# Start a batch's self-attention while the previous batch's cross-attention runs, and stop holding matmul PSUM tiles across scheduling steps

A Trainium2 kernel in Tile, reviewed for correctness before it was run.

## The reference

~~~python
import numpy as np
import jax
import jax.numpy as jnp
def _softmax(x, axis=-1):
    return jax.nn.softmax(x, axis=axis)
def _gelu(x):
    return jax.nn.gelu(x, approximate=True)
def _silu(x):
    return jax.nn.silu(x)
def _sigmoid(x):
    return jax.nn.sigmoid(x)
def _layernorm(x, axis=-1, eps=1e-05):
    m = jnp.mean(x, axis=axis, keepdims=True)
    v = jnp.var(x, axis=axis, keepdims=True)
    return (x - m) / jnp.sqrt(v + eps)
def _scatter_add(tgt, idx, src, axis=0):
    return tgt.at[idx].add(src)
def _segment_sum(src, seg, n):
    return jax.ops.segment_sum(src, seg, n)
kernel_name = 'mk_decoder_postln_d1_seqx_r4_fb9617'
def setup_inputs(seed: int=0):
    np.random.seed(seed)
    _w = jnp.asarray
    def _rec_inputs():
        import jax
        import jax.numpy as jnp
        _rk = jax.random.key(seed)
        x = -0.0002928 + 1 * jax.random.normal(jax.random.fold_in(_rk, 1), (8, 256, 512), jnp.float32)
        _lenS = 256 - jax.random.randint(jax.random.fold_in(_rk, 7), (8,), 0, max(1, 256 // 4) + 1, jnp.int32)
        _lenS2 = 256 - jax.random.randint(jax.random.fold_in(_rk, 8), (8,), 0, max(1, 256 // 4) + 1, jnp.int32)
        _ctx_2048P = jax.random.normal(jax.random.fold_in(_rk, 11), (8, 16, 512), jnp.float32)
        _ctx_2048c = jax.random.dirichlet(jax.random.fold_in(_rk, 511), 0.3 * jnp.ones((16,), jnp.float32), (8, 256))
        _ctx_2048t = jnp.einsum('bsk,bkd->bsd', _ctx_2048c, _ctx_2048P)
        _ctx_2048t = _ctx_2048t * jax.lax.rsqrt(jnp.mean(jnp.square(_ctx_2048t)) + 1e-12) * 0.953939
        ctx_2048 = -1.39393e-06 + 0.999914 * (_ctx_2048t + 0.3 * jax.random.normal(jax.random.fold_in(_rk, 611), (8, 256, 512), jnp.float32))
        return (x, ctx_2048)
    x, ctx_2048 = _rec_inputs()
    def _L0_attn_setup():
        import jax, jax.numpy as jnp
        import numpy as np
        NUM_HEADS = 16
        CHUNK = 128
        def _bitlinear(x, w, b):
            w_scale = jnp.maximum(jnp.mean(jnp.abs(w)), 1e-05)
            w_norm = w / w_scale
            w_q = jax.lax.stop_gradient(jnp.sign(w_norm) - w_norm) + w_norm
            x_scale = jnp.maximum(jnp.max(jnp.abs(x), axis=-1, keepdims=True), 1e-05)
            x_norm = x / x_scale * 127.0
            x_q = jax.lax.stop_gradient(jnp.round(x_norm) - x_norm) + x_norm
            return jnp.einsum('...i,oi->...o', x_q, w_q) * (x_scale * w_scale / 127.0) + b
        def _rmsnorm(x, w, eps=1e-06):
            return x * jax.lax.rsqrt(jnp.mean(x * x, axis=-1, keepdims=True) + eps) * w
        key = jax.random.key(seed)
        ks = jax.random.split(key, 8)
        B, N, C = (2, 1024, 512)
        def w(k, shape):
            return jax.random.normal(k, shape, jnp.float32) * 0.02
        return {'x': jax.random.normal(ks[0], (B, N, C), jnp.float32), 'qkv_w': w(ks[1], (3 * C, C)), 'qkv_b': w(ks[2], (3 * C,)), 'gate_w': w(ks[3], (C, C)), 'gate_b': w(ks[4], (C,)), 'proj_w': w(ks[5], (C, C)), 'proj_b': w(ks[6], (C,)), 'norm_w': jnp.ones((C,), jnp.float32)}
    _L0_attn_all = _L0_attn_setup()
    _L0_attn_in = {k: v for k, v in _L0_attn_all.items() if k in ('qkv_w', 'qkv_b', 'gate_w', 'gate_b', 'proj_w', 'proj_b', 'norm_w')}
    del _L0_attn_all
    def _L0_xattn_setup():
        import jax, jax.numpy as jnp
        import numpy as np
        HID = 512
        H = 32
        HK = 8
        G = H // HK
        D = HID // H
        T = 256
        W_ATT = 64
        W_SSM = 64
        def _heads(x, n):
            B, Tt, _ = x.shape
            return x.reshape(B, Tt, n, D).transpose(0, 2, 1, 3)
        def _attend(q, k, v):
            pos = jnp.arange(T)
            rel = pos[None, :] - pos[:, None]
            slopes = jnp.power(2.0, -8.0 * jnp.arange(H, dtype=jnp.float32) / H)
            alibi = slopes[:, None, None] * rel.astype(jnp.float32)
            bias = jnp.concatenate([alibi, alibi], axis=-1)
            delta = -rel
            ssm_mask = (delta >= 0) & (delta < W_SSM)
            att_mask = (delta >= 0) & (delta < W_ATT)
            mask = jnp.concatenate([ssm_mask, att_mask], axis=-1)
            scores = jnp.einsum('bhqd,bhkd->bhqk', q, k) / np.sqrt(D).astype(np.float32)
            scores = scores + bias[None]
            scores = jnp.where(mask[None, None], scores, -jnp.inf)
            wei = jax.nn.softmax(scores, axis=-1)
            return jnp.einsum('bhqk,bhkd->bhqd', wei, v)
        key = jax.random.key(seed)
        ks = jax.random.split(key, 8)
        s = lambda fan_in: 1.0 / np.sqrt(fan_in)
        return {'hidden_states': jax.random.normal(ks[0], (2, T, HID), jnp.float32), 'ssm_states': jax.random.normal(ks[1], (2, T, HID), jnp.float32), 'Wq': jax.random.normal(ks[2], (2 * HID, HID), jnp.float32) * s(2 * HID), 'Wk': jax.random.normal(ks[3], (HID, HK * D), jnp.float32) * s(HID), 'Wv': jax.random.normal(ks[4], (HID, HK * D), jnp.float32) * s(HID), 'Wsk': jax.random.normal(ks[5], (HID, HK * D), jnp.float32) * s(HID), 'Wsv': jax.random.normal(ks[6], (HID, HK * D), jnp.float32) * s(HID), 'Wo': jax.random.normal(ks[7], (HID, HID), jnp.float32) * s(HID)}
    _L0_xattn_all = _L0_xattn_setup()
    _L0_xattn_in = {k: v for k, v in _L0_xattn_all.items() if k in ('Wq', 'Wk', 'Wv', 'Wsk', 'Wsv', 'Wo')}
    del _L0_xattn_all
    def _L0_ffn_setup():
        import jax, jax.numpy as jnp
        import numpy as np
        B, S, D_IN, D_OUT, E, R = (4, 512, 512, 512, 8, 16)
        SCALING = 32.0 / 16.0
        key = jax.random.key(seed)
        ks = jax.random.split(key, 7)
        return {'x': jax.random.normal(ks[0], (B, S, D_IN), jnp.float32), 'base_w': jax.random.normal(ks[1], (D_OUT, D_IN), jnp.float32) * 0.02, 'base_b': jax.random.normal(ks[2], (D_OUT,), jnp.float32) * 0.02, 'router_w': jax.random.normal(ks[3], (E, D_IN), jnp.float32) * 0.02, 'router_b': jax.random.normal(ks[4], (E,), jnp.float32) * 0.02, 'lora_A': jax.random.normal(ks[5], (E, D_IN, R), jnp.float32) * 0.02, 'lora_B': jax.random.normal(ks[6], (E, R, D_OUT), jnp.float32) * 0.02}
    _L0_ffn_all = _L0_ffn_setup()
    _L0_ffn_in = {k: v for k, v in _L0_ffn_all.items() if k in ('base_w', 'base_b', 'router_w', 'router_b', 'lora_A', 'lora_B')}
    del _L0_ffn_all
    return {'x': x, 'ctx_2048': ctx_2048, 'L0_attn_qkv_w': _L0_attn_in['qkv_w'], 'L0_attn_qkv_b': _L0_attn_in['qkv_b'], 'L0_attn_gate_w': _L0_attn_in['gate_w'], 'L0_attn_gate_b': _L0_attn_in['gate_b'], 'L0_attn_proj_w': _L0_attn_in['proj_w'], 'L0_attn_proj_b': _L0_attn_in['proj_b'], 'L0_attn_norm_w': _L0_attn_in['norm_w'], 'L0_xattn_Wq': _L0_xattn_in['Wq'], 'L0_xattn_Wk': _L0_xattn_in['Wk'], 'L0_xattn_Wv': _L0_xattn_in['Wv'], 'L0_xattn_Wsk': _L0_xattn_in['Wsk'], 'L0_xattn_Wsv': _L0_xattn_in['Wsv'], 'L0_xattn_Wo': _L0_xattn_in['Wo'], 'L0_ffn_base_w': _L0_ffn_in['base_w'], 'L0_ffn_base_b': _L0_ffn_in['base_b'], 'L0_ffn_router_w': _L0_ffn_in['router_w'], 'L0_ffn_router_b': _L0_ffn_in['router_b'], 'L0_ffn_lora_A': _L0_ffn_in['lora_A'], 'L0_ffn_lora_B': _L0_ffn_in['lora_B']}
def reference(x, ctx_2048, L0_attn_qkv_w, L0_attn_qkv_b, L0_attn_gate_w, L0_attn_gate_b, L0_attn_proj_w, L0_attn_proj_b, L0_attn_norm_w, L0_xattn_Wq, L0_xattn_Wk, L0_xattn_Wv, L0_xattn_Wsk, L0_xattn_Wsv, L0_xattn_Wo, L0_ffn_base_w, L0_ffn_base_b, L0_ffn_router_w, L0_ffn_router_b, L0_ffn_lora_A, L0_ffn_lora_B):
    import jax
    import jax.numpy as jnp
    def _L0_attn_ref(x, qkv_w, qkv_b, gate_w, gate_b, proj_w, proj_b, norm_w):
        import jax, jax.numpy as jnp
        import numpy as np
        NUM_HEADS = 16
        CHUNK = 128
        def _bitlinear(x, w, b):
            w_scale = jnp.maximum(jnp.mean(jnp.abs(w)), 1e-05)
            w_norm = w / w_scale
            w_q = jax.lax.stop_gradient(jnp.sign(w_norm) - w_norm) + w_norm
            x_scale = jnp.maximum(jnp.max(jnp.abs(x), axis=-1, keepdims=True), 1e-05)
            x_norm = x / x_scale * 127.0
            x_q = jax.lax.stop_gradient(jnp.round(x_norm) - x_norm) + x_norm
            return jnp.einsum('...i,oi->...o', x_q, w_q) * (x_scale * w_scale / 127.0) + b
        def _rmsnorm(x, w, eps=1e-06):
            return x * jax.lax.rsqrt(jnp.mean(x * x, axis=-1, keepdims=True) + eps) * w
        B, N, C = x.shape
        H, L = (NUM_HEADS, CHUNK)
        D = C // H
        scale = D ** (-0.5)
        qkv = _bitlinear(x, qkv_w, qkv_b).reshape(B, N, 3, H, D)
        q, k, v = (qkv[:, :, 0], qkv[:, :, 1], qkv[:, :, 2])
        g = jax.nn.sigmoid(_bitlinear(x, gate_w, gate_b)).reshape(B, N, H, D)
        nc = N // L
        def chunks(t):
            return t.reshape(B, nc, L, H, D).transpose(1, 0, 2, 3, 4)
        qc, kc, vc, gc = map(chunks, (q, k, v, g))
        def step(kv_state, inp):
            qi, ki, vi, gi = inp
            attn = jax.nn.softmax(jnp.einsum('blhd,blgd->blhg', qi, ki) * scale, axis=-1)
            local = jnp.einsum('blhg,blgd->blhd', attn, vi)
            recur = jnp.einsum('blhd,bhde->blhe', qi, kv_state)
            decay = jnp.mean(gi, axis=1)[..., None]
            kv_update = jnp.einsum('blhd,blhe->bhde', ki, vi)
            return (kv_state * decay + kv_update, local + recur)
        kv0 = jnp.zeros((B, H, D, D), x.dtype)
        _, out = jax.lax.scan(step, kv0, (qc, kc, vc, gc))
        out = out.transpose(1, 0, 2, 3, 4).reshape(B, N, C)
        return _bitlinear(_rmsnorm(out, norm_w), proj_w, proj_b)
    def _L0_xattn_ref(hidden_states, ssm_states, Wq, Wk, Wv, Wsk, Wsv, Wo):
        import jax, jax.numpy as jnp
        import numpy as np
        HID = 512
        H = 32
        HK = 8
        G = H // HK
        D = HID // H
        T = 256
        W_ATT = 64
        W_SSM = 64
        def _heads(x, n):
            B, Tt, _ = x.shape
            return x.reshape(B, Tt, n, D).transpose(0, 2, 1, 3)
        def _attend(q, k, v):
            pos = jnp.arange(T)
            rel = pos[None, :] - pos[:, None]
            slopes = jnp.power(2.0, -8.0 * jnp.arange(H, dtype=jnp.float32) / H)
            alibi = slopes[:, None, None] * rel.astype(jnp.float32)
            bias = jnp.concatenate([alibi, alibi], axis=-1)
            delta = -rel
            ssm_mask = (delta >= 0) & (delta < W_SSM)
            att_mask = (delta >= 0) & (delta < W_ATT)
            mask = jnp.concatenate([ssm_mask, att_mask], axis=-1)
            scores = jnp.einsum('bhqd,bhkd->bhqk', q, k) / np.sqrt(D).astype(np.float32)
            scores = scores + bias[None]
            scores = jnp.where(mask[None, None], scores, -jnp.inf)
            wei = jax.nn.softmax(scores, axis=-1)
            return jnp.einsum('bhqk,bhkd->bhqd', wei, v)
        B = hidden_states.shape[0]
        q = _heads(jnp.concatenate([ssm_states, hidden_states], axis=-1) @ Wq, H)
        k = _heads(hidden_states @ Wk, HK)
        v = _heads(hidden_states @ Wv, HK)
        ssm_k = _heads(ssm_states @ Wsk, HK)
        ssm_v = _heads(ssm_states @ Wsv, HK)
        rep = lambda x: jnp.repeat(x, G, axis=1)
        kcat = jnp.concatenate([rep(ssm_k), rep(k)], axis=2)
        vcat = jnp.concatenate([rep(ssm_v), rep(v)], axis=2)
        o = _attend(q, kcat, vcat)
        o = o.transpose(0, 2, 1, 3).reshape(B, T, HID)
        return o @ Wo
    def _L0_ffn_ref(x, base_w, base_b, router_w, router_b, lora_A, lora_B):
        import jax, jax.numpy as jnp
        import numpy as np
        B, S, D_IN, D_OUT, E, R = (4, 512, 512, 512, 8, 16)
        SCALING = 32.0 / 16.0
        b, s, d_in = x.shape
        n = b * s
        e = lora_A.shape[0]
        d_out = lora_B.shape[-1]
        result = jnp.einsum('bsd,od->bso', x, base_w) + base_b
        logits = jnp.einsum('bsd,ed->bse', x, router_w) + router_b
        probs = jax.nn.softmax(logits.astype(jnp.float32), axis=-1)
        top_vals, top_idx = jax.lax.top_k(probs, 2)
        top_vals = top_vals / jnp.sum(top_vals, axis=-1, keepdims=True)
        top_vals = top_vals.astype(x.dtype)
        flat_idx = top_idx.reshape(n, 2)
        flat_val = top_vals.reshape(n, 2)
        gate = jnp.zeros((n, e), x.dtype).at[jnp.arange(n)[:, None], flat_idx].set(flat_val)
        xf = x.reshape(n, d_in)
        mid = jnp.einsum('nd,edr->ner', xf, lora_A)
        mid = mid * gate[:, :, None]
        lora_out = jnp.einsum('ner,erd->nd', mid, lora_B)
        return result + SCALING * lora_out.reshape(b, s, d_out)
    x = _layernorm(x + _L0_attn_ref(x, L0_attn_qkv_w, L0_attn_qkv_b, L0_attn_gate_w, L0_attn_gate_b, L0_attn_proj_w, L0_attn_proj_b, L0_attn_norm_w), axis=-1)
    x = _layernorm(x + _L0_xattn_ref(x, ctx_2048, L0_xattn_Wq, L0_xattn_Wk, L0_xattn_Wv, L0_xattn_Wsk, L0_xattn_Wsv, L0_xattn_Wo), axis=-1)
    x = _layernorm(x + _L0_ffn_ref(x, L0_ffn_base_w, L0_ffn_base_b, L0_ffn_router_w, L0_ffn_router_b, L0_ffn_lora_A, L0_ffn_lora_B), axis=-1)
    return x
_drawn_inputs = setup_inputs
def setup_inputs(seed=0):
    import zlib
    import numpy as np
    out = dict(_drawn_inputs(seed))
    spreads = {'L0_attn_norm_w': (1.0, 0.2)}
    factors = {'L0_attn_proj_b': 2.808, 'L0_ffn_base_b': 3.17, 'L0_ffn_router_b': 6.094}
    for name, (base, spread) in spreads.items():
        noise = np.random.default_rng([zlib.crc32(name.encode()), seed]).standard_normal(out[name].shape)
        drawn = base * np.exp(spread * noise) if base else spread * noise
        out[name] = jnp.asarray(drawn.astype(out[name].dtype))
    for name, factor in factors.items():
        out[name] = (out[name] * factor).astype(out[name].dtype)
    return out
~~~

## The kernel before

This version passed the check below.

~~~python
from contextlib import ExitStack
import concourse.bass as bass
import concourse.tile as tile
from concourse import mybir
from concourse.masks import make_identity
from concourse._compat import with_exitstack
F32 = mybir.dt.float32
BF16 = mybir.dt.bfloat16
U32 = mybir.dt.uint32
AF = mybir.ActivationFunctionType
ALU = mybir.AluOpType
AX = mybir.AxisListType
P = 128
C = 512
KC = C // P
H1, D1 = 16, 32
H2, HK, G2, D2, W2 = 32, 8, 4, 16, 64
NKB = 4
E, R = 8, 16
SCALING = 32.0 / 16.0
LN_EPS = 1e-5
RMS_EPS = 1e-6
ROUND = 1.5 * 2.0**23
MASKED = -1e30
@with_exitstack
def decoder_kernel(
    ctx: ExitStack,
    tc: tile.TileContext,
    x: bass.AP,
    ctxT: bass.AP,
    qkv_wT: bass.AP,
    qkv_b: bass.AP,
    proj_wT: bass.AP,
    proj_b: bass.AP,
    norm_w: bass.AP,
    wq: bass.AP,
    wk: bass.AP,
    wv: bass.AP,
    wsk: bass.AP,
    wsv: bass.AP,
    wo: bass.AP,
    base_wT: bass.AP,
    base_b: bass.AP,
    mid_w: bass.AP,
    router_b: bass.AP,
    lora_b: bass.AP,
    out: bass.AP,
):
    nc = tc.nc
    B, T, _ = x.shape
    NT = T // P
    const = ctx.enter_context(tc.tile_pool(name="const", bufs=1))
    psum = ctx.enter_context(tc.tile_pool(name="psum", bufs=2, space=bass.MemoryType.PSUM))
    def mm_tile(name):
        return psum.tile([P, C], F32, tag="mm", name=name, bufs=2)
    def tr_tile(name, dt=F32):
        return psum.tile([P, KC, P], dt, tag="mm", name=name, bufs=2)
    def sc_tile(name):
        return psum.tile([P, 2, C], F32, tag="sc", name=name, bufs=2)
    def mm(out, left, right, **how):
        tc.keep_in_program_order(nc.tensor.matmul(out, left, right, **how))
    def tr(out, src, by):
        tc.keep_in_program_order(nc.tensor.transpose(out, src, by))
    ident = const.tile([P, P], F32, name="ident")
    make_identity(nc, ident)
    ident_h = const.tile([P, P], BF16, name="ident_h")
    nc.vector.tensor_copy(ident_h, ident)
    ones = const.tile([P, P], F32, name="ones")
    nc.vector.memset(ones, 1.0)
    neg_half = const.tile([P, 1], F32, name="neg_half")
    nc.vector.memset(neg_half, -0.5)
    def row_tile(src, n, name):
        t = const.tile([P, n], F32, name=name)
        nc.scalar.dma_start(t, src.to_broadcast([P, n]))
        return t
    wqkv = const.tile([P, KC, 3 * C], BF16, name="wqkv")
    wproj = const.tile([P, KC, C], BF16, name="wproj")
    def bit_weights(pool, src, dst, name):
        n = src.shape[1] // C
        sums = const.tile([P, n], F32, name=f"{name}_sums")
        for i in range(n):
            w = pool.tile([P, KC, C], F32, tag="stage", name=f"{name}_{i}")
            nc.sync.dma_start(
                w, src[:, i * C : (i + 1) * C].rearrange("(k p) o -> p k o", p=P)
            )
            nc.vector.tensor_reduce(
                sums[:, i : i + 1], w, AX.XY, ALU.add, apply_absolute_value=True
            )
            nc.scalar.activation(dst[:, :, i * C : (i + 1) * C], w, AF.Sign)
        total = mm_tile(f"{name}_total")
        for i in range(n):
            mm(total[:, 0:1], ones, sums[:, i : i + 1], start=(i == 0), stop=(i == n - 1))
        scale = const.tile([P, 1], F32, name=f"{name}_scale")
        nc.vector.tensor_scalar(
            scale, total[:, 0:1], 1.0 / (src.shape[0] * src.shape[1]), 1e-5, ALU.mult, ALU.max
        )
        nc.vector.tensor_scalar(scale, scale, 1.0 / 127.0, None, ALU.mult)
        return scale
    xin = ctx.enter_context(tc.tile_pool(name="xin", bufs=2))
    x_tiles, c_tiles = {}, {}
    def load_x(b):
        x_tiles[b] = xin.tile([P, NT, C], F32, tag="x", name=f"x_{b}")
        nc.sync.dma_start(x_tiles[b], x[b].rearrange("(c p) d -> p c d", p=P))
    def load_ctx(b):
        c_tiles[b] = xin.tile([P, KC, T], F32, tag="ctx", name=f"ctx_{b}", bufs=1)
        nc.sync.dma_start(
            c_tiles[b], ctxT[:, b * T : (b + 1) * T].rearrange("(k p) t -> p k t", p=P)
        )
    load_x(0)
    load_ctx(0)
    load_x(1)
    with tc.tile_pool(name="stage", bufs=2) as stage:
        qkv_scale = bit_weights(stage, qkv_wT, wqkv, "qkv")
        proj_scale = bit_weights(stage, proj_wT, wproj, "proj")
    qkv_bias = row_tile(qkv_b, 3 * C, "qkv_bias")
    proj_bias = row_tile(proj_b, C, "proj_bias")
    norm_row = row_tile(norm_w, C, "norm_row")
    def load_w(src, name):
        k, n = src.shape[0] // P, src.shape[1]
        t = const.tile([P, k, n], F32, name=name)
        nc.scalar.dma_start(t, src.rearrange("(k p) n -> p k n", p=P))
        return t
    wq_sb = load_w(wq, "wq_sb")
    wk_sb, wv_sb = load_w(wk, "wk_sb"), load_w(wv, "wv_sb")
    wsk_sb, wsv_sb = load_w(wsk, "wsk_sb"), load_w(wsv, "wsv_sb")
    wo_sb = load_w(wo, "wo_sb")
    base_sb = load_w(base_wT, "base_sb")
    mid_sb = load_w(mid_w, "mid_sb")
    lora_sb = const.tile([P, C], F32, name="lora_sb")
    nc.scalar.dma_start(lora_sb, lora_b)
    base_bias = row_tile(base_b, C, "base_bias")
    router_bias = row_tile(router_b, E, "router_bias")
    experts = const.tile([P, E], F32, name="experts")
    nc.gpsimd.iota(
        experts, [[1, E]], base=0, channel_multiplier=0, allow_small_or_imprecise_dtypes=True
    )
    parity = const.tile([P, 2], F32, name="parity")
    nc.vector.tensor_reduce(
        parity, ident.rearrange("p (g s d) -> p s g d", s=2, d=D2), AX.XY, ALU.add
    )
    slope_row = const.tile([1, H2], F32, name="slope_row")
    for gp in range(2):
        for kv in range(HK):
            for g2 in range(2):
                i = (gp * HK + kv) * 2 + g2
                h = kv * G2 + 2 * gp + g2
                nc.any.memset(slope_row[:, i : i + 1], 2.0 ** (-8.0 * h / H2))
    slope = const.tile([H2, 1], F32, name="slope")
    nc.sync.dma_start(slope, slope_row)
    def split3(parts, src, scratch, sign=1.0):
        nc.scalar.activation(parts[0], src, AF.Copy, scale=sign)
        nc.vector.scalar_tensor_tensor(
            scratch, src, sign, parts[0], ALU.mult, ALU.subtract
        )
        nc.gpsimd.tensor_copy(parts[1], scratch)
        nc.gpsimd.tensor_tensor(parts[2], scratch, parts[1], ALU.subtract)
    qb_rows = W2 + 6
    q_left = const.tile([qb_rows, P], BF16, name="q_left")
    nc.vector.memset(q_left, 0.0)
    for g2 in range(2):
        nc.vector.tensor_copy(q_left[0:W2, g2 * W2 : (g2 + 1) * W2], ident[0:W2, 0:W2])
        cols = q_left[W2:qb_rows, g2 * W2 : (g2 + 1) * W2]
        nc.gpsimd.memset(cols, 1.0)
        if g2 == 0:
            nc.gpsimd.affine_select(
                cols, cols, [[0, W2]], ALU.is_ge, 0.0, base=2, channel_multiplier=-1
            )
        else:
            nc.gpsimd.affine_select(
                cols, cols, [[0, W2]], ALU.is_ge, 0.0, base=-3, channel_multiplier=1
            )
    q_right = const.tile([qb_rows, 2, 4, 2, 2, P], BF16, name="q_right")
    q_mask = q_right[0:W2].rearrange("q a r p j (s k) -> q (a r p) j s k", s=2)
    nc.gpsimd.memset(q_mask, 0.0)
    nc.gpsimd.affine_select(
        q_mask,
        q_mask,
        [[0, 16], [W2, 2], [0, 2], [1, W2]],
        ALU.is_ge,
        MASKED,
        base=-1,
        channel_multiplier=-1,
    )
    nc.gpsimd.affine_select(
        q_mask,
        q_mask,
        [[0, 16], [-W2, 2], [0, 2], [-1, W2]],
        ALU.is_ge,
        MASKED,
        base=W2,
        channel_multiplier=1,
    )
    with tc.tile_pool(name="alibi", bufs=1) as alibi:
        keys = alibi.tile([H2, 2, 2, W2], F32, name="keys")
        nc.gpsimd.iota(
            keys,
            [[W2, 2], [0, 2], [1, W2]],
            base=0,
            channel_multiplier=0,
            allow_small_or_imprecise_dtypes=True,
        )
        nc.vector.tensor_scalar(keys, keys, slope, None, ALU.mult)
        parts = alibi.tile([H2, 3, 2, 2, W2], BF16, name="key_parts")
        rest = alibi.tile([H2, 2, 2, W2], F32, name="key_rest")
        split3([parts[:, i] for i in range(3)], keys, rest)
        for g2 in range(2):
            for i in range(3):
                row = W2 + 3 * g2 + i
                nc.sync.dma_start(
                    q_right[row : row + 1].rearrange("o a r p j k -> o (a r p) (j k)"),
                    parts[g2:H2:2, i].rearrange("h j s k -> h (j s k)"),
                )
        k_rows = 99
        k_left = const.tile([k_rows, P], BF16, name="k_left")
        for s in range(2):
            nc.vector.tensor_copy(k_left[0:W2, s * W2 : (s + 1) * W2], ident[0:W2, 0:W2])
        nc.vector.memset(k_left[W2 : W2 + 32], 1.0)
        nc.gpsimd.iota(
            k_left[96:k_rows],
            [[0, 2], [1, W2]],
            base=0,
            channel_multiplier=0,
            allow_small_or_imprecise_dtypes=True,
        )
        k_rights = [
            const.tile([k_rows, 2, H2, W2], BF16, name=f"k_right_{i}") for i in range(2)
        ]
        first = k_rights[0]
        nc.gpsimd.memset(first[0:W2], 0.0)
        nc.gpsimd.affine_select(
            first[0:W2, 0],
            first[0:W2, 0],
            [[0, H2], [1, W2]],
            ALU.is_ge,
            MASKED,
            base=0,
            channel_multiplier=-1,
        )
        nc.gpsimd.affine_select(
            first[0:W2, 1],
            first[0:W2, 1],
            [[0, H2], [-1, W2]],
            ALU.is_ge,
            MASKED,
            base=-1,
            channel_multiplier=1,
        )
        nc.vector.memset(first[W2 : W2 + 32], 0.0)
        for times, rows, halves in ((1.0, 96, (0, 1)), (float(W2), 67, (0,))):
            wide = alibi.tile([H2, W2], F32, tag="wide", name=f"wide_{rows}")
            nc.vector.memset(wide, times)
            nc.vector.tensor_scalar(wide, wide, slope, None, ALU.mult)
            wparts = alibi.tile([H2, 3, W2], BF16, tag="wparts", name=f"wparts_{rows}")
            wrest = alibi.tile([H2, W2], F32, tag="wrest", name=f"wrest_{rows}")
            split3([wparts[:, i] for i in range(3)], wide, wrest)
            for i in range(3):
                for half in halves:
                    nc.sync.dma_start(first[rows + i : rows + i + 1, half], wparts[:, i])
        for other_right in k_rights[1:]:
            nc.sync.dma_start(other_right, first)
    vk = const.tile([P, NKB, 2, 4, 2, D2], F32, name="values")
    nc.gpsimd.memset(vk, 0.0)
    one_rows = const.tile([P, 2, 2, D2], F32, name="one_rows")
    nc.vector.memset(one_rows, 0.0)
    for p in range(2):
        nc.vector.memset(one_rows[:, p, p], 1.0)
    same = const.tile([P, P], BF16, name="same")
    nc.gpsimd.memset(same, 1.0)
    other = const.tile([P, C], BF16, name="other")
    nc.gpsimd.memset(other, 0.0)
    for r in range(4):
        for t, fill, pattern in (
            (same, 0.0, [[1, 8], [0, H1]]),
            (other, MASKED, [[0, 4], [1, 8], [0, H1]]),
        ):
            rows = t[32 * r : 32 * r + 32]
            nc.gpsimd.affine_select(
                rows,
                rows,
                pattern,
                ALU.is_equal,
                fill,
                base=0,
                channel_multiplier=-1,
            )
    same_k = const.tile([P, P], BF16, name="same_k")
    nc.gpsimd.tensor_copy(same_k, same)
    ones_h = const.tile([4, P], BF16, name="ones_h")
    nc.vector.memset(ones_h, 1.0)
    for k in range(3):
        nc.sync.dma_start(same_k[8 + k : P : 32], ones_h)
    other_ks = [const.tile([P, C], BF16, name=f"other_k_{i}") for i in range(2)]
    for other_k in other_ks:
        nc.gpsimd.tensor_copy(other_k, other)
    state = const.tile([P, KC, P], F32, name="state")
    nc.gpsimd.memset(state, 0.0)
    work = ctx.enter_context(tc.tile_pool(name="work", bufs=2))
    small = ctx.enter_context(tc.tile_pool(name="small", bufs=4))
    def inv_sqrt(dst, src, mul, add, name):
        t = small.tile([P, 1], F32, tag="var", name=f"{name}_v")
        nc.gpsimd.tensor_scalar(t, src, mul, add, ALU.mult, ALU.add)
        nc.gpsimd.tensor_tensor(dst, t, neg_half, ALU.pow)
    def layer_norm(z, name):
        stats = small.tile([P, 6], F32, tag="stats", name=f"{name}_st")
        nc.vector.bn_stats(stats, z)
        mv = small.tile([P, 2], F32, tag="mv", name=f"{name}_mv")
        nc.vector.bn_aggr(mv, stats)
        rstd = small.tile([P, 1], F32, tag="rstd", name=f"{name}_r")
        inv_sqrt(rstd, mv[:, 1:2], 1.0, LN_EPS, name)
        nc.vector.tensor_scalar(z, z, mv[:, 0:1], rstd, ALU.subtract, ALU.mult)
    def quantize(src, scaled, w_scale, name):
        amax = small.tile([P, 1], F32, tag="amax", name=f"{name}_a")
        nc.vector.tensor_reduce(amax, src, AX.X, ALU.max, apply_absolute_value=True)
        nc.vector.tensor_scalar(amax, amax, 1e-5, None, ALU.max)
        inv = small.tile([P, 1], F32, tag="inv", name=f"{name}_i")
        nc.vector.reciprocal(inv, amax)
        oscale = small.tile([P, 1], F32, tag="oscale", name=f"{name}_s")
        nc.vector.tensor_scalar(oscale, amax, w_scale, None, ALU.mult)
        nc.vector.tensor_scalar(scaled, src, inv, 127.0, ALU.mult, ALU.mult)
        q = work.tile([P, C], BF16, tag="quant", name=f"{name}_q")
        nc.vector.tensor_scalar(q, scaled, ROUND, ROUND, ALU.add, ALU.subtract)
        return q, oscale
    def transpose_rows(dst, src, name):
        tp = tr_tile(name, src.dtype)
        by = ident_h if src.dtype == BF16 else ident
        for k in range(KC):
            tr(tp[:, k, :], src[:, k * P : (k + 1) * P], by)
        nc.scalar.copy(dst, tp)
    done = set()
    def step(length, wait=0.0, banks=(), after=None):
        return length, wait, banks, after
    def weave(threads):
        clock, pairs, turn = 0.0, [0.0, 0.0], 0
        threads = [[thread, next(thread), 0.0] for thread in threads]
        while threads:
            best = None
            for t in threads:
                (length, wait, banks, after), since = t[1:]
                if after is not None and after not in done:
                    continue
                start = max(
                    clock, since + wait, *(pairs[(turn + i) % 2] for i in range(len(banks)))
                )
                if best is None or start < best[0]:
                    best = start, t
            start, t = best
            length, _, banks, _ = t[1]
            clock = start + length
            for drain in banks:
                pairs[turn] = clock + drain
                turn = 1 - turn
            t[1] = next(t[0], None)
            t[2] = clock
            if t[1] is None:
                threads.remove(t)
    x1s, x2s = {}, {}
    def attention(b, c):
        n = f"a{b}_{c}"
        if c:
            yield step(0.0, after=("a_av", b, c - 1))
        elif b:
            yield step(0.0, after=("x", b - 1))
        xc = x_tiles[b][:, c, :]
        q, oscale = quantize(
            xc, work.tile([P, C], F32, tag="xn", name=f"{n}_n", bufs=1), qkv_scale, n
        )
        yield step(0.3, 3.0)
        xqT = work.tile([P, KC, P], BF16, tag="quantT", name=f"{n}_qT")
        transpose_rows(xqT, q, f"{n}_qp")
        yield step(2.7, 1.0)
        qkv = work.tile([P, 3, H1, D1], F32, tag="qkv", name=f"{n}_qkv", bufs=1)
        for i in range(3):
            ps = mm_tile(f"{n}_qkv{i}")
            for kc in range(KC):
                mm(
                    ps,
                    xqT[:, kc, :],
                    wqkv[:, kc, i * C : (i + 1) * C],
                    start=(kc == 0),
                    stop=(kc == KC - 1),
                )
            nc.vector.scalar_tensor_tensor(
                qkv[:, i].rearrange("p h d -> p (h d)"),
                ps,
                oscale,
                qkv_bias[:, i * C : (i + 1) * C],
                ALU.mult,
                ALU.add,
            )
        vg = work.tile([P, 4, 4, D1], F32, tag="vg", name=f"{n}_vg", bufs=1)
        for r in range(4):
            for t in range(4):
                at = 32 * r + 8 * t
                nc.sync.dma_start(vg[:, r, t, :], qkv[at : at + 8, 2])
        qkT = work.tile([P, 2, 32 * H1], F32, tag="qkT", name=f"{n}_qkT", bufs=1)
        for i in range(2):
            nc.vector.transpose(qkT[:, i].rearrange("p (l h) -> p h l", h=H1), qkv[:, i])
        def scores(left, right, of, with_, name):
            pair = [sc_tile(f"{name}{rp}") for rp in range(2)]
            banks = [pair[r // 2][:, r % 2] for r in range(4)]
            rows = [slice(32 * r, 32 * r + 32) for r in range(4)]
            for r in range(4):
                mm(banks[r], left[rows[r]], right[rows[r]], start=True, stop=False)
            for t in range(4):
                cols = slice(t * P, (t + 1) * P)
                for r in range(4):
                    mm(
                        banks[r][:, cols],
                        qkT[rows[r], of, cols],
                        qkT[rows[r], with_, cols],
                        start=False,
                        stop=(t == 3),
                    )
            return pair
        yield step(1.5, 4.0, banks=(1.3, 2.5))
        top = small.tile([P, 4, 4], F32, tag="top", name=f"{n}_top")
        for rp, sc in enumerate(scores(same, other, 0, 1, f"{n}_sc")):
            nc.vector.tensor_reduce(
                top[:, 2 * rp : 2 * rp + 2],
                sc.rearrange("p r (t m) -> p r t m", m=P),
                AX.X,
                ALU.max,
            )
        yield step(0.3, 3.0)
        tp = mm_tile(f"{n}_topT")
        mm(tp[0:16, 0:P], top.rearrange("p r t -> p (r t)"), ident, start=True, stop=True)
        parts = small.tile([16, 3, P], BF16, tag="tparts", name=f"{n}_tparts", bufs=2)
        rest = small.tile([16, P], F32, tag="trest", name=f"{n}_trest", bufs=1)
        split3([parts[:, k] for k in range(3)], tp[0:16, 0:P], rest, -1.0)
        other_k = other_ks[c % 2]
        for k in range(3):
            nc.sync.dma_start(other_k[8 + k : P : 32], parts[:, k])
        qc, kc_, vc = (qkv[:, i].rearrange("p h d -> p (h d)") for i in range(3))
        if c == 0:
            yield step(0.9)
            kv = mm_tile(f"{n}_kv").rearrange("p (j e) -> p j e", e=P)
            for j in range(KC):
                cols = slice(j * P, (j + 1) * P)
                mm(kv[:, j, :], kc_[:, cols], vc[:, cols], start=True, stop=True)
            for r in range(4):
                rows = slice(32 * r, 32 * r + 32)
                nc.scalar.copy(state[rows, :, rows], kv[rows, :, rows])
            yield step(1.5, 4.0, banks=(1.2, 2.3))
        else:
            yield step(0.5)
            qT = work.tile([P, KC, P], F32, tag="qT", name=f"{n}_qT", bufs=1)
            transpose_rows(qT, qc, f"{n}_qTp")
            yield step(1.5, 4.4, banks=(1.2, 2.3))
        prs = []
        for rp, sc in enumerate(scores(same_k, other_k, 1, 0, f"{n}_st")):
            pr = work.tile([P, 2, C], F32, tag="pr", name=f"{n}_pr{rp}")
            nc.scalar.activation(pr, sc, AF.Exp, scale=D1**-0.5)
            prs.append(pr)
        yield step(2.1, 2.6, banks=(1.8,))
        avs = sc_tile(f"{n}_avs")
        for t in range(4):
            cols = slice(t * P, (t + 1) * P)
            for r in range(4):
                mm(
                    avs[32 * r : 32 * r + 32, 0, cols],
                    vg[:, r, t, :],
                    prs[r // 2][:, r % 2, cols],
                    start=True,
                    stop=True,
                )
        for r in range(4):
            mm(
                avs[32 * r : 32 * r + 32, 1],
                ones[:, 0:32],
                prs[r // 2][:, r % 2],
                start=True,
                stop=True,
            )
        o = work.tile([P, H1, D1], F32, tag="o", name=f"{n}_o", bufs=1)
        of = o.rearrange("p h d -> p (h d)")
        nc.vector.transpose(o, avs[:, 0].rearrange("p (l h) -> p h l", h=H1))
        rsum = work.tile([P, H1, D1], F32, tag="xn", name=f"{n}_rsum", bufs=1)
        nc.vector.transpose(rsum, avs[:, 1].rearrange("p (l h) -> p h l", h=H1))
        rs = small.tile([P, H1, 1], F32, tag="rs", name=f"{n}_rs", bufs=2)
        nc.vector.reciprocal(rs, rsum[:, :, 0:1])
        nc.vector.tensor_tensor(o, o, rs.to_broadcast([P, H1, D1]), ALU.mult)
        if c:
            yield step(0.9, 0.5)
            rec = mm_tile(f"{n}_rec").rearrange("p (j e) -> p j e", e=P)
            for j in range(KC):
                mm(rec[:, j, :], qT[:, j, :], state[:, j, :], start=True, stop=True)
            nc.vector.tensor_tensor(of, rec.rearrange("p j e -> p (j e)"), of, ALU.add)
        xn = work.tile([P, C], F32, tag="xn", name=f"{n}_xn", bufs=1)
        ss = small.tile([P, 1], F32, tag="ss", name=f"{n}_ss")
        nc.scalar.activation(xn, of, AF.Square, accum_out=ss)
        rms = small.tile([P, 1], F32, tag="rms", name=f"{n}_rms")
        inv_sqrt(rms, ss, 1.0 / C, RMS_EPS, f"{n}_rms")
        nc.vector.scalar_tensor_tensor(xn, of, rms, norm_row, ALU.mult, ALU.mult)
        q, pscale = quantize(xn, xn, proj_scale, f"{n}_p")
        if c == 0:
            x1s[b] = work.tile([P, NT, C], F32, tag="x1", name=f"x1_{b}")
        z = x1s[b][:, c, :]
        nc.gpsimd.tensor_tensor(z, xc, proj_bias, ALU.add)
        done.add(("a_av", b, c))
        yield step(0.3, 8.0)
        oqT = work.tile([P, KC, P], BF16, tag="quantT", name=f"{n}_pqT")
        transpose_rows(oqT, q, f"{n}_pqp")
        yield step(0.9, 1.0)
        ps = mm_tile(f"{n}_proj")
        for kc in range(KC):
            mm(ps, oqT[:, kc, :], wproj[:, kc, :], start=(kc == 0), stop=(kc == KC - 1))
        nc.vector.scalar_tensor_tensor(z, ps, pscale, z, ALU.mult, ALU.add)
        layer_norm(z, f"{n}_ln")
        if c and b + 2 < B:
            load_x(b + 2)
        done.add(("a", b, c))
    def cross_attention(b):
        n = f"c{b}"
        if b:
            yield step(0.0, after=("x_t", b - 1))
        ct = c_tiles[b]
        xT = work.tile([P, KC, T], F32, tag="xT", name=f"{n}_xT", bufs=1)
        for c in range(NT):
            yield step(0.5, 4.0 if b == 0 else 0.0, after=("a", b, c))
            transpose_rows(xT[:, :, c * P : (c + 1) * P], x1s[b][:, c, :], f"{n}_xTp{c}")
        x1 = x1s.pop(b)
        yield step(3.5, 0.8)
        kT = work.tile([P, 2, NKB, 2, W2], F32, tag="k2T", name=f"{n}_kT", bufs=1)
        ps = mm_tile(f"{n}_k").rearrange("p (s t) -> p s t", t=T)
        for s, (w, src) in enumerate(((wsk_sb, ct), (wk_sb, xT))):
            for kc in range(KC):
                mm(ps[:, s, :], w[:, kc, :], src[:, kc, :], start=(kc == 0), stop=(kc == KC - 1))
        for par in range(2):
            nc.vector.tensor_scalar(
                kT[:, par],
                ps.rearrange("p s (j k) -> p j s k", k=W2),
                parity[:, par : par + 1],
                None,
                ALU.mult,
            )
        qT = work.tile([P, NKB, G2, W2], F32, tag="q2T", name=f"{n}_qT", bufs=1)
        for gp in range(G2 // 2):
            for gi in range(2):
                yield step(3.5)
                g = 2 * gp + gi
                if gi == 0:
                    ps = mm_tile(f"{n}_q{gp}").rearrange("p (g t) -> p g t", t=T)
                for kc in range(2 * KC):
                    mm(
                        ps[:, gi, :],
                        wq_sb[:, kc, g * P : (g + 1) * P],
                        (ct if kc < KC else xT)[:, kc % KC, :],
                        start=(kc == 0),
                        stop=(kc == 2 * KC - 1),
                    )
            nc.scalar.activation(
                qT[:, :, 2 * gp : 2 * gp + 2, :].rearrange("p i g q -> p g i q"),
                ps.rearrange("p g (i q) -> p g i q", q=W2),
                AF.Copy,
                scale=D2**-0.5,
            )
        yield step(4.5, after=("x", b - 1) if b else None)
        ps = mm_tile(f"{n}_v").rearrange("p (j f) -> p j f", f=P)
        for j in range(NKB):
            for s, (w, src) in enumerate(((wsv_sb, ct), (wv_sb, xT))):
                for kc in range(KC):
                    mm(
                        ps[s * W2 : (s + 1) * W2, j, :],
                        src[:, kc, j * W2 : (j + 1) * W2],
                        w[:, kc, :],
                        start=(kc == 0),
                        stop=(kc == KC - 1),
                    )
        for p in range(2):
            nc.scalar.copy(
                vk[:, :, p, :, p, :],
                ps.rearrange("k j (r p d) -> k j r p d", p=2, d=D2)[:, :, :, p, :],
            )
        if b + 1 < B:
            load_ctx(b + 1)
        def put(half_of, parts, which):
            for at in range(2):
                i = 2 * half_of + at
                for j, half in ((i, 0), (i - 1, 1)):
                    if j >= 0 and which(j):
                        for k in range(3):
                            row = k_rights[j % 2][W2 + k : W2 + k + 1, half]
                            nc.sync.dma_start(row, parts[16 * at : 16 * at + 16, k])
        mx = small.tile([P, NKB, 2, HK], F32, tag="mx", name=f"{n}_mx", bufs=2)
        later = None
        def maxima(half_of):
            tp = mm_tile(f"{n}_mxT{half_of}")
            mm(
                tp[0:32, 0:P],
                mx[:, 2 * half_of : 2 * half_of + 2].rearrange("p i g k -> p (i g k)"),
                ident,
                start=True,
                stop=True,
            )
            parts = small.tile([32, 3, P], BF16, tag="parts", name=f"{n}_parts{half_of}", bufs=2)
            rest = small.tile([32, P], F32, tag="rest", name=f"{n}_rest{half_of}", bufs=1)
            split3([parts[:, k] for k in range(3)], tp[0:32, 0:P], rest, -1.0)
            put(half_of, parts, lambda j: j < 2)
            return parts
        for i in range(NKB):
            j0, nk = (i - 1, 4 * W2) if i else (0, 2 * W2)
            for gp in range(2):
                yield step(2.0 if i else 1.2, 1.0 if i + gp == 0 else 0.0, banks=(1.2, 2.3))
                scs = [sc_tile(f"{n}_s{i}{gp}{rp}") for rp in range(2)]
                banks = [
                    scs[r // 2][:, r % 2, 0 : 2 * nk].rearrange("p (a k) -> p a k", k=nk)
                    for r in range(4)
                ]
                for r in range(4):
                    mm(
                        banks[r],
                        q_left,
                        q_right[:, gp, r].rearrange("q p j k -> q p (j k)")[:, :, 4 * W2 - nk :],
                        start=True,
                        stop=False,
                    )
                for r in range(4):
                    rows = slice(32 * r, 32 * r + 32)
                    mm(
                        banks[r],
                        qT[rows, i, 2 * gp : 2 * gp + 2, :].rearrange("k g q -> k (g q)"),
                        kT[rows, :, j0 : i + 1].rearrange("k p j s t -> k p (j s t)"),
                        start=False,
                        stop=True,
                    )
                for rp, sc in enumerate(scs):
                    nc.vector.tensor_reduce(
                        mx[:, i, gp, 4 * rp : 4 * rp + 4].rearrange("p (r a) -> p r a", r=2),
                        sc[:, :, 0 : 2 * nk].rearrange("p r (a k) -> p r a k", a=2),
                        AX.X,
                        ALU.max,
                    )
                if i == 2 and gp == 0:
                    yield step(0.3)
                    maxima(0)
        yield step(0.3, 2.8)
        later = maxima(1)
        avs, ready = {}, []
        def gather(j, p, prs):
            for half in range(2 if j < NKB - 1 else 1):
                if p == 0 and (half or j == 0):
                    avs[j + half] = psum.tile([P, C], F32, tag="av", name=f"{n}_av{j + half}")
                for what in range(2):
                    for r in range(4):
                        mm(
                            avs[j + half][32 * r : 32 * r + 32, what * 256 : (what + 1) * 256],
                            (one_rows[:, p] if what else vk[:, j, p, r]).rearrange(
                                "k p d -> k (p d)"
                            ),
                            prs[r // 2][:, r % 2, half * 256 : half * 256 + 256],
                            start=(p == what == 0 and (half == 1 or j == 0)),
                            stop=(p == what == 1 and half == 0),
                            skip_group_check=True,
                        )
        def average(j):
            av = avs.pop(j)
            rs = work.tile([P, G2, W2], F32, tag="rs2", name=f"{n}_rs{j}", bufs=1)
            nc.vector.reciprocal(rs, av[:, 256:512].rearrange("p (g q) -> p g q", q=W2))
            nc.vector.tensor_tensor(
                oTs[j // 2][:, :, j % 2, :],
                av[:, 0:256].rearrange("p (g q) -> p g q", q=W2),
                rs,
                ALU.mult,
            )
        def project(qb):
            oT = oTs.pop(qb)
            ps = mm_tile(f"{n}_wo{qb}")
            for g in range(G2):
                mm(
                    ps,
                    oT[:, g].rearrange("k i q -> k (i q)"),
                    wo_sb[:, g, :],
                    start=(g == 0),
                    stop=(g == G2 - 1),
                )
            z = x2s[b][:, qb, :]
            nc.vector.tensor_tensor(z, ps, x1[:, qb, :], ALU.add)
            layer_norm(z, f"{n}_ln{qb}")
            done.add(("x", b, qb))
        oTs = {}
        waiting = None
        x2s[b] = work.tile([P, NT, C], F32, tag="x2", name=f"x2_{b}", bufs=1)
        for j in range(NKB):
            nb = 2 if j < NKB - 1 else 1
            for p in range(2):
                yield step(
                    1.0 + nb / 2, 4.5 if j + p == 0 else 0.0, banks=(0.5 + nb / 3, 1.0 + 2 * nb / 3)
                )
                scs = [sc_tile(f"{n}_t{j}{p}{rp}") for rp in range(2)]
                banks = [scs[r // 2][:, r % 2, 0 : nb * 256] for r in range(4)]
                right = k_rights[j % 2].rearrange("k i (a v e) q -> k i a v (e q)", a=2, e=2)
                for r in range(4):
                    mm(
                        banks[r].rearrange("p (i a e) -> p i a e", i=nb, a=2),
                        k_left,
                        right[:, 0:nb, :, 2 * r + p, :],
                        start=True,
                        stop=False,
                    )
                for r in range(4):
                    rows = slice(32 * r, 32 * r + 32)
                    mm(
                        banks[r],
                        kT[rows, p, j].rearrange("k s t -> k (s t)"),
                        qT[rows, j : j + nb].rearrange("k i g q -> k (i g q)"),
                        start=False,
                        stop=True,
                    )
                prs = []
                for rp, sc in enumerate(scs):
                    pr = work.tile([P, 2, C], F32, tag="pr2", name=f"{n}_pr{j}{p}{rp}", bufs=5)
                    nc.scalar.activation(
                        pr[:, :, 0 : nb * 256], sc[:, :, 0 : nb * 256], AF.Exp
                    )
                    prs.append(pr)
                if waiting:
                    yield step(1.8)
                    gather(*waiting)
                    wj, wp, _ = waiting
                    if wp:
                        if wj % 2 == 0:
                            oTs[wj // 2] = work.tile(
                                [P, G2, 2, W2], F32, tag="oT", name=f"{n}_oT{wj // 2}", bufs=1
                            )
                        average(wj)
                waiting = j, p, prs
                if p and j < 2:
                    put(1, later, lambda at: at == j + 2)
            if j == 2:
                yield step(3.5, 1.0, after=("f", b - 1) if b else None)
                project(0)
        done.add(("x_t", b))
        yield step(0.9, 1.3)
        gather(*waiting)
        average(NKB - 1)
        done.add(("x", b))
        yield step(3.5, 3.5)
        project(1)
    def feed_forward(b, c):
        n = f"f{b}_{c}"
        yield step(0.0, after=("x", b, c))
        if c:
            yield step(0.0, after=("f_y", b, 0))
        xc = x2s[b][:, c, :]
        yield step(0.5, 4.0)
        xT = work.tile([P, KC, P], F32, tag="x2T", name=f"{n}_xT", bufs=1)
        transpose_rows(xT, xc, f"{n}_xTp")
        nc.gpsimd.tensor_tensor(xc, xc, base_bias, ALU.add)
        yield step(1.0, 0.8)
        mid = mm_tile(f"{n}_mid")
        for kc in range(KC):
            mm(
                mid[:, 0 : P + E],
                xT[:, kc, :],
                mid_sb[:, kc, :],
                start=(kc == 0),
                stop=(kc == KC - 1),
            )
        lg = small.tile([P, E], F32, tag="lg", name=f"{n}_lg")
        nc.vector.tensor_tensor(lg, mid[:, P : P + E], router_bias, ALU.add)
        ntop = small.tile([P, 1], F32, tag="ntop", name=f"{n}_nt")
        nc.vector.tensor_reduce(ntop, lg, AX.X, ALU.max, negate=True)
        nc.scalar.activation(lg, lg, AF.Exp, bias=ntop)
        best = small.tile([P, 8], F32, tag="best", name=f"{n}_b")
        nc.vector.max(best, lg)
        which = small.tile([P, 8], U32, tag="which", name=f"{n}_w")
        nc.vector.max_index(which, best, lg)
        whichf = small.tile([P, 2], F32, tag="whichf", name=f"{n}_wf")
        nc.vector.tensor_copy(whichf, which[:, 0:2])
        den = small.tile([P, 1], F32, tag="den", name=f"{n}_d")
        nc.vector.tensor_tensor(den, best[:, 0:1], best[:, 1:2], ALU.add)
        nc.vector.reciprocal(den, den)
        wts = small.tile([P, 2], F32, tag="wts", name=f"{n}_wt")
        nc.vector.tensor_scalar(wts, best[:, 0:2], den, SCALING, ALU.mult, ALU.mult)
        gate = small.tile([P, E], F32, tag="gate", name=f"{n}_g")
        nc.vector.tensor_scalar(
            gate, experts, whichf[:, 0:1], wts[:, 0:1], ALU.is_equal, ALU.mult
        )
        gate2 = small.tile([P, E], F32, tag="gate2", name=f"{n}_g2")
        nc.vector.tensor_scalar(
            gate2, experts, whichf[:, 1:2], wts[:, 1:2], ALU.is_equal, ALU.mult
        )
        nc.vector.tensor_tensor(gate, gate, gate2, ALU.add)
        gm = work.tile([P, E, R], F32, tag="gm", name=f"{n}_gm", bufs=1)
        nc.vector.tensor_tensor(
            gm,
            mid[:, 0:P].rearrange("p (e r) -> p e r", r=R),
            gate[:, :, None].to_broadcast([P, E, R]),
            ALU.mult,
        )
        yield step(3.5)
        ps = mm_tile(f"{n}_y")
        for kc in range(KC):
            mm(ps, xT[:, kc, :], base_sb[:, kc, :], start=(kc == 0), stop=False)
        yield step(0.1, 1.0)
        tp = tr_tile(f"{n}_gmTp")
        tr(tp[:, 0, :], gm.rearrange("p e r -> p (e r)"), ident)
        gmT = work.tile([P, P], F32, tag="gmT", name=f"{n}_gmT", bufs=1)
        nc.scalar.copy(gmT, tp[:, 0, :])
        yield step(0.9, 0.5)
        mm(ps, gmT, lora_sb, start=False, stop=True)
        nc.vector.tensor_tensor(xc, ps, xc, ALU.add)
        layer_norm(xc, f"{n}_ln")
        nc.sync.dma_start(out[b, c * P : (c + 1) * P, :], xc)
        done.add(("f_y", b, c))
        if c == NT - 1:
            done.add(("f", b))
    weave(
        [attention(b, c) for b in range(B) for c in range(NT)]
        + [feed_forward(b, c) for b in range(B) for c in range(NT)]
        + [cross_attention(b) for b in range(B)]
    )
def kernel(**inputs):
    import numpy as np
    import concourse.bacc as bacc
    from concourse.bass_utils import run_bass_kernel_spmd
    def get(name):
        return np.asarray(inputs[name])
    ctx = get("ctx_2048")
    lora_a = get("L0_ffn_lora_A")
    host = {
        "x": get("x"),
        "ctxT": ctx.reshape(-1, C).T,
        "qkv_wT": get("L0_attn_qkv_w").T,
        "qkv_b": get("L0_attn_qkv_b")[None],
        "proj_wT": get("L0_attn_proj_w").T,
        "proj_b": get("L0_attn_proj_b")[None],
        "norm_w": get("L0_attn_norm_w")[None],
        "wq": get("L0_xattn_Wq").reshape(2 * C, HK, G2, D2).transpose(0, 2, 1, 3).reshape(2 * C, C),
        "wk": get("L0_xattn_Wk"),
        "wv": get("L0_xattn_Wv"),
        "wsk": get("L0_xattn_Wsk"),
        "wsv": get("L0_xattn_Wsv"),
        "wo": get("L0_xattn_Wo").reshape(HK, G2, D2, C).transpose(1, 0, 2, 3).reshape(C, C),
        "base_wT": get("L0_ffn_base_w").T,
        "base_b": get("L0_ffn_base_b")[None],
        "mid_w": np.concatenate(
            [lora_a.transpose(1, 0, 2).reshape(C, E * R), get("L0_ffn_router_w").T], axis=1
        ),
        "router_b": get("L0_ffn_router_b")[None],
        "lora_b": get("L0_ffn_lora_B").reshape(E * R, C),
    }
    nc = bacc.Bacc("TRN2", target_bir_lowering=False, num_devices=1)
    arrays, args = {}, []
    for name, a in host.items():
        a = np.ascontiguousarray(a)
        arrays[f"in_{name}_dram"] = a
        args.append(
            nc.dram_tensor(
                f"in_{name}_dram", a.shape, mybir.dt.from_np(a.dtype), kind="ExternalInput"
            ).ap()
        )
    args.append(nc.dram_tensor("out_0_dram", host["x"].shape, F32, kind="ExternalOutput").ap())
    with tile.TileContext(nc) as tc:
        decoder_kernel(tc, *args)
    r = run_bass_kernel_spmd(nc, [arrays], core_ids=[0])
    return r.results[0]["out_0_dram"]
~~~

## The change

The change lets `attention(b, 0)` start once the previous batch's self-attention is finished and cross-attention of batch `b - 2` is over, so two stages of neighbouring batches interleave on the engines. To make that interleaving safe for the two `mm` PSUM slots, the cross-attention query projection now takes one bank per group and empties it in the same step. The feed-forward likewise does its gate transpose first, then issues the base and LoRA matmuls as one uninterrupted accumulation. The arithmetic is meant to stay the same.

~~~diff
--- before.py
+++ after.py
@@ -355,12 +355,12 @@
                 threads.remove(t)
     x1s, x2s = {}, {}
     def attention(b, c):
         n = f"a{b}_{c}"
-        if c:
-            yield step(0.0, after=("a_av", b, c - 1))
-        elif b:
-            yield step(0.0, after=("x", b - 1))
+        if b > 1 and not c:
+            yield step(0.0, after=("x", b - 2))
+        if b or c:
+            yield step(0.0, after=("a_av", b, c - 1) if c else ("a", b - 1, NT - 1))
         xc = x_tiles[b][:, c, :]
         q, oscale = quantize(
             xc, work.tile([P, C], F32, tag="xn", name=f"{n}_n", bufs=1), qkv_scale, n
         )
@@ -533,25 +533,22 @@
                 None,
                 ALU.mult,
             )
         qT = work.tile([P, NKB, G2, W2], F32, tag="q2T", name=f"{n}_qT", bufs=1)
-        for gp in range(G2 // 2):
-            for gi in range(2):
-                yield step(3.5)
-                g = 2 * gp + gi
-                if gi == 0:
-                    ps = mm_tile(f"{n}_q{gp}").rearrange("p (g t) -> p g t", t=T)
-                for kc in range(2 * KC):
-                    mm(
-                        ps[:, gi, :],
-                        wq_sb[:, kc, g * P : (g + 1) * P],
-                        (ct if kc < KC else xT)[:, kc % KC, :],
-                        start=(kc == 0),
-                        stop=(kc == 2 * KC - 1),
-                    )
+        for g in range(G2):
+            yield step(3.5)
+            ps = mm_tile(f"{n}_q{g}")[:, 0:T]
+            for kc in range(2 * KC):
+                mm(
+                    ps,
+                    wq_sb[:, kc, g * P : (g + 1) * P],
+                    (ct if kc < KC else xT)[:, kc % KC, :],
+                    start=(kc == 0),
+                    stop=(kc == 2 * KC - 1),
+                )
             nc.scalar.activation(
-                qT[:, :, 2 * gp : 2 * gp + 2, :].rearrange("p i g q -> p g i q"),
-                ps.rearrange("p g (i q) -> p g i q", q=W2),
+                qT[:, :, g, :],
+                ps.rearrange("p (i q) -> p i q", q=W2),
                 AF.Copy,
                 scale=D2**-0.5,
             )
         yield step(4.5, after=("x", b - 1) if b else None)
@@ -787,18 +784,17 @@
             mid[:, 0:P].rearrange("p (e r) -> p e r", r=R),
             gate[:, :, None].to_broadcast([P, E, R]),
             ALU.mult,
         )
-        yield step(3.5)
-        ps = mm_tile(f"{n}_y")
-        for kc in range(KC):
-            mm(ps, xT[:, kc, :], base_sb[:, kc, :], start=(kc == 0), stop=False)
-        yield step(0.1, 1.0)
+        yield step(0.1, 4.0)
         tp = tr_tile(f"{n}_gmTp")
         tr(tp[:, 0, :], gm.rearrange("p e r -> p (e r)"), ident)
         gmT = work.tile([P, P], F32, tag="gmT", name=f"{n}_gmT", bufs=1)
         nc.scalar.copy(gmT, tp[:, 0, :])
-        yield step(0.9, 0.5)
+        yield step(4.4, 0.5)
+        ps = mm_tile(f"{n}_y")
+        for kc in range(KC):
+            mm(ps, xT[:, kc, :], base_sb[:, kc, :], start=(kc == 0), stop=False)
         mm(ps, gmT, lora_sb, start=False, stop=True)
         nc.vector.tensor_tensor(xc, ps, xc, ALU.add)
         layer_norm(xc, f"{n}_ln")
         nc.sync.dma_start(out[b, c * P : (c + 1) * P, :], xc)
~~~

## The check

The check is the build for the chip, then a run in the instruction-level simulator with its race detector on. The run must end, and the outputs must be finite and agree with the reference within bounds. The ways it can end:

A. it passes
B. a data race: two accesses to the same memory (SBUF, PSUM or DRAM) that nothing orders
C. a semaphore race: a wait that different increments can meet, or an increment or clear that is not ordered with a wait and can change what the wait sees
D. deadlock or hang: instructions wait on each other for ever, whether the build finds the cycle, the simulator stops, or the run times out
E. NaN or inf turns up in an output or on the way
F. wrong values: finite, but they differ from the reference by more than the check allows
G. a read of memory that was never written or still holds another tile's data, or an access out of bounds
H. the build refuses the kernel: no space, an operand or instruction that the hardware rules do not allow, or a check of the builder such as low-precision accumulation
I. the chip stops the program with an error

## The review, before the run

The new overlap is `attention(b+1)` against `cross_attention(b)`. Tile orders the data, so the main hazard is slot deadlock. For each tag, it is enough that all accesses to the tile being displaced are emitted before the first write of its successor; `mm` and `tr` pin PE to program order, so a PE instruction that waits holds up the ones emitted after it.

**PSUM budget.** `mm` takes 2 x 1 bank, `sc` 2 x 2 and `av` 2 x 1, which is 8 banks and unchanged.

**`mm` slots.** The old code held `ps` across a yield in the query loop and held `y` across two yields while `gmTp` needed a slot. Both holds are gone. In each step of all three generators the `mm` tile is allocated, filled and read before the next `yield`; this covers `mid`, whose last reader is the `gm` multiply. No interleaving can need a third slot.

**`sc` slots.** Attention and cross-attention now alternate on this tag. Each pair is consumed by a reduce or `Exp` emitted before the next yield, and `avs` is read by its two transposes at once. Safe. `av` belongs to cross-attention alone, and `avs[2]` first appears after `average(0)`.

**`x1`, two slots; least trusted place.** `x1_b` displaces `x1_{b-2}`, whose last reader is `project(1)`. That call comes after `done.add(("x", b))`, so the gate `after=("x", b - 2)` does not cover it by itself. `project(1)` becomes eligible 3.5 after the gate. The first write, `nc.gpsimd.tensor_tensor(z, xc, proj_bias, ALU.add)`, comes after attention steps with waits 3.0, 1.0, 4.0, 3.0, 4.0 and 2.6, or 17.6 of waiting plus about 9 of step length. Attention and feed-forward win ties in `weave`. Only `f(b-2, 0)` can compete there, with few steps and waits of its own, and cross `b-1` comes later in the list. `project(1)` is emitted well before.

**`x` input tiles.** `load_x(b + 2)` is issued after the last `xc` reads of batch `b`. `x_tiles[b]` exists before `attention(b, 0)` runs, because `("a", b-1, 1)` follows `("a", b-2, 1)`.

**Single-buffered attention tags (`xn`, `qkv`, `vg`, `qkT`, `qT`, `trest`, `o`).** These are used only by attention. `("a", b - 1, NT - 1)` or `("a_av", b, c - 1)` keeps their uses in sequence. `quant` has at most two live and `oscale` stays within four.

**Cross-attention tags.** `xT`, `k2T` and `q2T` are reused only after `("x_t", b-1)`, by which time every score matmul is emitted. `vk` is still rewritten after `("x", b - 1)`. `x2` is still guarded by `("f", b - 1)`. `oT` of the next batch comes long after `project(1)`.

**Constants.** `state`, `other_ks` and `k_rights` are written and read in program order with tracked dependencies, so no untracked race appears.

**`weave` termination.** Attention waits on earlier `x`, `a` and `a_av`, cross-attention on its own `a` and earlier `x_t`, `x` and `f`, and feed-forward on `x` and the earlier `f_y`. There is no cycle, and key shapes match: `("x", b)` is a 2-tuple and `("a", b, c)` a 3-tuple.

**Shapes.** `mm_tile(...)[:, 0:T]` is [128, 256] and rearranges to [128, 4, 64], matching `qT[:, :, g, :]`. The mapping equals the old group pair.

**Accumulation.** The query bank now has a single group with `start` at `kc == 0` and `stop` at 7. The Trainium skill's PSUM page says a starting matmul clears flags over the whole bank; here no other open group shares it. `y` starts at `kc == 0` and stops on the LoRA matmul, in the same order of sums.

**Feed-forward.** `xT`, `gm` and `gmT` each have one slot. `f_y` and the `("f", b - 1)` gate serialise them, including the later `xT` reads.

**SBUF space.** No tile or buffer count was added.

Chances: A 0.90, B 0.015, C 0.01, D 0.04, E 0.005, F 0.01, G 0.005, H 0.01, I 0.005.

Forecast: A

## The result

The version passed the check.

## An earlier try

An earlier version of this change deadlocked:

~~~text
DeadlockException: Deadlock detected!
Tile ctx_2_2013 (needed by I-2014, InstDMACopy from kernel.py::106) is waiting for a slot of tag 'ctx' of pool 'xin' (bufs=1); all of that tag's slots are held by ctx_1_907.
Tile x_4_2341 (needed by I-2342, InstDMACopy from kernel.py::103) is waiting for a slot of tag 'x' of pool 'xin' (bufs=2); all of that tag's slots are held by x_2_713, x_3_1320.
Tile x1_3_2974 (needed by I-2975, InstTensorTensor from kernel.py::498) is waiting for a slot of tag 'x1' of pool 'work' (bufs=2); all of that tag's slots are held by x1_1_994, x1_2_1953.
Tile f0_1_gmTp_1894 (needed by I-1895, InstMatmult from kernel.py::63) is waiting for a slot of tag 'mm' of pool 'psum' (bufs=2); all of that tag's slots are held by c1_q1_1806, f0_1_y_1863.
If the tiles on a line above must be live at the same time, raise bufs= for their tag or give some of them another tag.
  line 854, in kernel: with tile.TileContext(nc) as tc:
~~~

From that version to this one:

~~~diff
--- before.py
+++ after.py
@@ -534,23 +534,20 @@
                 ALU.mult,
             )
         qT = work.tile([P, NKB, G2, W2], F32, tag="q2T", name=f"{n}_qT", bufs=1)
-        for gp in range(G2 // 2):
-            for gi in range(2):
-                yield step(3.5)
-                g = 2 * gp + gi
-                if gi == 0:
-                    ps = mm_tile(f"{n}_q{gp}").rearrange("p (g t) -> p g t", t=T)
-                for kc in range(2 * KC):
-                    mm(
-                        ps[:, gi, :],
-                        wq_sb[:, kc, g * P : (g + 1) * P],
-                        (ct if kc < KC else xT)[:, kc % KC, :],
-                        start=(kc == 0),
-                        stop=(kc == 2 * KC - 1),
-                    )
+        for g in range(G2):
+            yield step(3.5)
+            ps = mm_tile(f"{n}_q{g}")[:, 0:T]
+            for kc in range(2 * KC):
+                mm(
+                    ps,
+                    wq_sb[:, kc, g * P : (g + 1) * P],
+                    (ct if kc < KC else xT)[:, kc % KC, :],
+                    start=(kc == 0),
+                    stop=(kc == 2 * KC - 1),
+                )
             nc.scalar.activation(
-                qT[:, :, 2 * gp : 2 * gp + 2, :].rearrange("p i g q -> p g i q"),
-                ps.rearrange("p g (i q) -> p g i q", q=W2),
+                qT[:, :, g, :],
+                ps.rearrange("p (i q) -> p i q", q=W2),
                 AF.Copy,
                 scale=D2**-0.5,
             )
@@ -788,16 +785,15 @@
             gate[:, :, None].to_broadcast([P, E, R]),
             ALU.mult,
         )
-        yield step(3.5)
-        ps = mm_tile(f"{n}_y")
-        for kc in range(KC):
-            mm(ps, xT[:, kc, :], base_sb[:, kc, :], start=(kc == 0), stop=False)
-        yield step(0.1, 1.0)
+        yield step(0.1, 4.0)
         tp = tr_tile(f"{n}_gmTp")
         tr(tp[:, 0, :], gm.rearrange("p e r -> p (e r)"), ident)
         gmT = work.tile([P, P], F32, tag="gmT", name=f"{n}_gmT", bufs=1)
         nc.scalar.copy(gmT, tp[:, 0, :])
-        yield step(0.9, 0.5)
+        yield step(4.4, 0.5)
+        ps = mm_tile(f"{n}_y")
+        for kc in range(KC):
+            mm(ps, xT[:, kc, :], base_sb[:, kc, :], start=(kc == 0), stop=False)
         mm(ps, gmT, lora_sb, start=False, stop=True)
         nc.vector.tensor_tensor(xc, ps, xc, ALU.add)
         layer_norm(xc, f"{n}_ln")
~~~

## Which parts matter

Each of these was run through the same check:

- the change without its part at lines 537 to 553 (from `for gp in range(G2 // 2):`) of the kernel before: passed the check

## Why

**`mm` slots.** The pool has two slots for this tag. In the earlier try, the tool message says they were held by `c1_q1_1806` and `f0_1_y_1863`, while `f0_1_gmTp_1894` waited for one.

The code of that try explains why neither could be released:
- `q1` is the second query tile of `cross_attention(1)`, because it was named `f"{n}_q{gp}"`. It was allocated at `gi == 0` and stayed open over a `yield` until the `gi == 1` matmuls and the `nc.scalar.activation` that reads it.
- `y` stayed open until `mm(ps, gmT, lora_sb, start=False, stop=True)` and the `tensor_tensor` that reads it. That matmul needs `gmT`, and `gmT` is copied from `gmTp`.
- `mm` and `tr` keep TensorE in program order, so any later matmuls that would finish `q1` could not pass the waiting transpose.

**Why the new gate exposed it.** The version before the change held the same two tiles across yields and passed. There `attention(b, 0)` waited for `("x", b - 1)`. With the new gate, batch 1 self-attention can finish earlier, so the queries of `c1` can meet the feed-forward of batch 0. The failed try shows that they did.

**What the change does.** The query step allocates `ps = mm_tile(f"{n}_q{g}")[:, 0:T]`, fills it and reads it before the next `yield`. The feed-forward now finishes `gmTp` before it allocates `y`, and `y` is consumed in the same step. No `mm` tile crosses a yield, so the accesses that free an `mm` slot are all emitted before the next step's `mm` tiles.

**Which part is needed.** The run without the query part at lines 537 to 553 passed. The feed-forward reorder is therefore enough here. One held query tile plus one tile used inside a step makes two, and `("x_t", b - 1)` lets only one cross-attention hold a query tile at a time. Keeping the query part but restoring the old feed-forward order was not run. By the same count it leaves one held tile, `y`, so it should fit.

**Other lines of the deadlock message.** The waits on `ctx_2`, `x_4` and `x1_3` vanished although no `bufs` changed and only the `mm` use was rearranged. They read as work queued behind the blocked TensorE.

**`x1`.** The gate `("x", b - 2)` is set before `project(1)`, the last reader of `x1_{b-2}`. The first write of `x1_b` comes after seven attention steps with 17.6 of waits, while `project(1)` has a wait of 3.5. This margin comes from the step lengths and waits given to `weave`, not from a `done` key. The passing runs cover this schedule only. Changed step lengths were not run.

**Values.** `y` still sums the four base products and then the LoRA product, with `start` on the first and `stop` on the last. Each query group has its own start and stop, and no other open group shares its bank. `[:, 0:T]` reshapes to 4 by 64, matching `qT[:, :, g, :]`.

**Single buffers.** `xT`, `k2T` and `q2T` stay behind `("x_t", b - 1)`, `vk` behind `("x", b - 1)`, and the first write of `x2` behind `("f", b - 1)`. The attention-only tags stay in one chain through `a_av` and `("a", b - 1, NT - 1)`.

## On a chip

A simulator pass does not show that the overlap saves time, since the lengths passed to `step` are estimates in the code and no timing is shown. Small differences in values also stay open: no run shown here was on a chip.

## The review in hindsight

The forecast was right. The deciding step was the `mm` count: "In each step of all three generators the `mm` tile is allocated, filled and read before the next `yield`". It named both removed holds, the query `ps` and `y`, which are the two holders in the earlier try's message.

It treated the two repairs as one. The same count would have shown that either alone leaves one held tile plus one tile used within a step, which fits two slots. The run without the query part confirms half of this.

It gave least trust to `x1`, and correctly saw that the `("x", b - 2)` gate does not cover `project(1)`. The closing words "emitted well before" rest on step lengths and on a competing feed-forward thread whose steps were not added up, so that point was argued rather than closed.

## What to carry to other kernels

When a change lets more coroutines interleave over a small pool, list every tile that stays open across a `yield`, and add the tiles a step needs while they are open. Here two held tiles plus one transpose needed three of two slots and deadlocked. Removing one hold, the feed-forward one, was enough to pass. A passing schedule does not show that two holds are safe, because the version before this change had both and passed under its old gates, and the earlier try had both and deadlocked under the new ones.
